# A change to a kernel

A Trainium2 kernel in raw Bass. Each change is traced through the code before it is run; then its result is given, and at the end why.

## The inputs

From the reference program:

~~~python
kernel_name = 'mk_cond_seq_d2_seqx_r4_29a394'
~~~

The reference program's inputs, by name, type and shape:

~~~text
x: float32 [16, 256, 256]
cond_2048: float32 [16, 512]
mask_BxSx1_fk1: float32 [16, 256, 1]
mask_BxS_ik0: int32 [16, 256]
L0_cond_ln_w: float32 [256]
L0_cond_ln_b: float32 [256]
L0_cond_Wq: float32 [256, 256]
L0_cond_bq: float32 [256]
L0_cond_Wk: float32 [256, 256]
L0_cond_bk: float32 [256]
L0_cond_Wv: float32 [256, 256]
L0_cond_bv: float32 [256]
L0_cond_W_emb: float32 [512, 512]
L0_cond_b_emb: float32 [512]
L0_cond_ln2_w: float32 [256]
L0_cond_ln2_b: float32 [256]
L0_cond_W_out: float32 [256, 256]
L0_cond_b_out: float32 [256]
L1_cond_norm_scale: float32 [256]
L1_cond_norm_bias: float32 [256]
L1_cond_Wq: float32 [256, 256]
L1_cond_bq: float32 [256]
L1_cond_Wk: float32 [256, 256]
L1_cond_bk: float32 [256]
L1_cond_Wv: float32 [256, 256]
L1_cond_bv: float32 [256]
L1_cond_film_emb_W: float32 [512, 512]
L1_cond_film_emb_b: float32 [512]
L1_cond_film_norm_scale: float32 [256]
L1_cond_film_norm_bias: float32 [256]
L1_cond_film_out_W: float32 [256, 256]
L1_cond_film_out_b: float32 [256]
~~~

## The kernel

This version passes the check below. Parts that the changes do not touch are left out, as marked.

~~~python
from contextlib import ExitStack
import concourse.bass as bass
from concourse import mybir
P = 128
ACT = mybir.ActivationFunctionType
ALU = mybir.AluOpType
F32 = mybir.dt.float32
F16 = mybir.dt.float16
I32 = mybir.dt.int32
AX_X = mybir.AxisListType.X
EPS = 1e-5
Z_SCALE = 256.0
W_SCALE = 64.0
G_SCALE = 64.0
QKV_SCALE = Z_SCALE * W_SCALE
G = 32
OUT_SCALE = G_SCALE * W_SCALE * 2.0
MASK0 = 1.0e6
MASK1 = 1.0e30
BIG = 3.0e38
COLUMNS = 14
class Item:
    def __init__(self, index, sequences, layers):
        self.index = index
        self.parity = index % 2
        self.exists = 0 <= index < sequences * layers
        self.layer = index // sequences
        self.sequence = index - self.layer * sequences
        self.first_two = index < 2
        self.starts_layer = index % sequences == 0
def two_layers(nc, x, cond_t, mask0_row, mask1_row, mask0_col, mask1_col, identity, indicators,
               columns, rows, w_in, w_emb, w_out, out):
    B, S, D = x.shape
    L = w_in.shape[0]
    TE = w_emb.shape[1]
    T, C, EC = S // P, D // P, TE // P
    DH = (32, 16)
    HEADS = [D // d for d in DH]
    HC = [P // d for d in DH]
    N = T * D
    W = 3 * D
    LAST = B * L
    SCALE_ON_DVE, SHIFT_ON_DVE = LAST - 2, LAST - 2
# ... lines 44 to 50 stand in the diff
    x_dram = x.rearrange("b (t p) f -> p b t f", p=P)
    out_dram = out.rearrange("b (t p) f -> p b t f", p=P)
    mask_dram = nc.dram_tensor("mask_rows", (L, B, S), F32, kind="Internal").ap()
    film_dram = nc.dram_tensor("film_rows", (L, 4 * B, P), F32, kind="Internal").ap()
    ctx = ExitStack()
    with ctx:
        def sb(name, shape, dt=F32):
            return ctx.enter_context(nc.sbuf_tensor(name, shape, dt))
        def pair(name, shape, dt=F32):
            return [sb(f"{name}{i}", shape, dt) for i in range(2)]
        def bank(name, banks=1):
            return ctx.enter_context(nc.psum_tensor(name, [P, banks * BANK], F32))
        def sem(name):
            return ctx.enter_context(nc.semaphore(name))
        x_all = sb("x_all", [P, B * N])
        ident = sb("ident", [P, P])
        head_ind = sb("head_ind", [P, sum(HC)])
        block_mask = [None, sb("block_mask1", [P, P])]
        col = sb("col", [P, L * COLUMNS])
        w_raw = [sb(f"w_raw{l}", [P, C * W]) for l in range(L)]
        wo_raw = [sb(f"wo_raw{l}", [P, C * D]) for l in range(L)]
        bo = 2 * D
        wemb = [sb(f"wemb{l}", [P, EC * 2 * D]) for l in range(L)]
        row_b = [sb(f"row_b{l}", [P, 3 * D]) for l in range(L)]
        w_hi = [sb(f"w_hi{l}", [P, C * W], F16) for l in range(L)]
        w_lo = [sb(f"w_lo{l}", [P, C * W], F16) for l in range(L)]
        lnw = [sb(f"lnw{l}", [P, C]) for l in range(L)]
        wo_hi = [sb(f"wo_hi{l}", [P, C * D], F16) for l in range(L)]
        wo_lo = [sb(f"wo_lo{l}", [P, C * D], F16) for l in range(L)]
        fold = [sb(f"fold{l}", [P, C * P]) for l in range(L)]
        kb = [sb(f"kb{l}", [P, C * P]) for l in range(L)]
        qv_row = sb("qv_row", [P, 2 * D])
        bias_row, bias_ones = sb("bias_row", [1, 2 * D]), sb("bias_ones", [1, P])
        cond = sb("cond", [P, EC * B])
        cond_s = sb("cond_s", [P, EC * G])
        film_parts, part_sum = sb("film_parts", [P, 2 * D]), sb("part_sum", [P, B])
        cond_tanh_half = sb("cond_tanh_half", [P, EC * B])
        film = [sb(f"film{l}", [P, 4 * B]) for l in range(L)]
        film_col = [sb(f"film_col{l}", [P, 4 * B]) for l in range(L)]
        film_row = [sb(f"film_row{l}", [4 * B, P]) for l in range(L)]
        v_mask = [sb(f"v_mask{l}", [P, B * T]) for l in range(L)]
        m0c = sb("m0c", [P, B * T])
        m1c = sb("m1c", [P, B * T], I32)
        m0r = sb("m0r", [B, S])
# ... lines 95 to 153 left out
        g_turned, gt_made = map(sem, ("g_turned", "gt_made"))
# ... lines 155 to 165 left out
        y_done, y_rsum_ready, y_n_ready, y_bn, y_stats_ready = map(
            sem, ("y_done", "y_rsum_ready", "y_n_ready", "y_bn", "y_stats_ready"))
# ... lines 168 to 171 left out
        x_plus_ready, o_done, x_new, out_out = map(sem, ("x_plus_ready", "o_done", "x_new", "out_out"))
        block = ctx.enter_context(nc.Block())
        def item(front, back):
            return Item(front - back, B, L)
        def at(j):
            return Item(j, B, L)
        def do(operation, a, *rest):
            if a.exists:
                operation(a, *rest)
# ... lines 181 to 206 left out
        def out_bank(a):
            late = (ps_eo[:, :], ps_k[:, :], ps_eq[:, :], ps_y[:, 0:BANK], ps_y[:, BANK:2 * BANK])
            return late[(a.index - LAST_OUTS) % len(late)] if a.index >= LAST_OUTS else ps_eo[:, :]
# ... lines 210 to 214 left out
        def _(sp):
# ... lines 216 to 271 left out
            def turn_g_high(a):
                j, p = a.index, a.parity
                sp.wait_ge(g_hi_ready, j + 1)
                if not a.first_two:
                    sp.wait_ge(o_done, j - 1)
                sp.dma_start_transpose(gt_hi[p][:, :].rearrange("p (m r) -> p m r", r=P), g_hi[p][:, :])\
                  .then_inc(gt_hi_in[p], 16)
            def turn_g_low(a):
                j, p = a.index, a.parity
                sp.wait_ge(g_lo_ready, j + 1)
                if not a.first_two:
                    sp.wait_ge(o_done, j - 1)
                sp.dma_start_transpose(gt_lo[p][:, :].rearrange("p (m r) -> p m r", r=P), g_lo[p][:, :])\
                  .then_inc(gt_lo_in[p], 16)
            def store(a):
                if a.layer == L - 1:
                    sp.wait_ge(x_new, a.index + 1)
                    sp.dma_start(out_dram[:, a.sequence:a.sequence + 1],
                                 sequence_of(a).rearrange("p (a t f) -> p a t f", a=1, t=T)).then_inc(out_out, 16)
            def first_steps():
                load_column_terms()
                load_k_weights()
                load_masks()
                load_qv_weights()
                store_mask_rows()
                load_bias_rows()
                mask_row(at(0))
                mask_row(at(1))
                mask_row(at(2))
                mask_row(at(3))
                store_film_rows(0)
                film_rows_of(at(0))
                turn_z_low(at(4))
                turn_z_high(at(4))
                mask_row(at(4))
                film_rows_of(at(1))
                turn_z_low(at(5))
                turn_z_high(at(5))
                mask_row(at(5))
                film_rows_of(at(2))
                mask_row(at(6))
                turn_z_low(at(6))
                turn_z_high(at(6))
                turn_g_high(at(0))
                turn_g_low(at(0))
                mask_row(at(7))
                film_rows_of(at(3))
                turn_g_high(at(1))
                turn_z_low(at(7))
                turn_z_high(at(7))
                turn_g_low(at(1))
                film_rows_of(at(4))
                turn_z_low(at(8))
                turn_z_high(at(8))
                mask_row(at(8))
                film_rows_of(at(5))
                turn_g_low(at(2))
                turn_g_high(at(2))
                turn_z_low(at(9))
                turn_z_high(at(9))
            def step(s):
                do(film_rows_of, item(s, 10))
                do(mask_row, item(s, 7))
# ... lines 335 to 342 stand in the diff
                store(at(25))
                store(at(26))
                store(at(27))
                store(at(28))
                store(at(29))
                store(at(30))
                store(at(31))
            first_steps()
            for s in range(16, 43):
                step(s)
            last_steps()
            sp.wait_ge(out_out, 16 * B)
        @block.scalar
        def _(act):
            def load(tile, source, sem):
                act.dma_start(tile, source).then_inc(sem, 16)
            def load_chunked(tile, source, chunks, sem):
                load(tile[:, :].rearrange("p (c n) -> p c n", c=chunks), source.rearrange("(c p) n -> p c n", p=P), sem)
            def load_sequences(first, n, sem):
                load(x_all[:, first * N:(first + n) * N].rearrange("p (a t f) -> p a t f", a=n, t=T),
                     x_dram[:, first:first + n], sem)
            def load_group(i):
                load_sequences(*X_GROUPS[i], x_in[i])
            def load_identity():
                load(ident[:, :], identity, ident_in)
            def load_indicators():
                load(head_ind[:, :], indicators, const_in)
            def exp_table():
                act.wait_ge(consts_made, 1)
                nc.scalar.activation(act_first[:, :], neg_half[:, :], ACT.Exp)
            def load_embedding(l, c):
                load(wemb[l][:, c * 2 * D:(c + 1) * 2 * D], w_emb[l, c * P:(c + 1) * P, :], wemb_in[l])
            def load_out_weights(l):
                load_chunked(wo_raw[l], w_out[l], C, wo_in[l])
            def load_in_weights(l):
                load_chunked(w_raw[l], w_in[l], C, wqv_in[l])
            def load_rows(l):
                load(row_b[l][:, :], rows[l].partition_broadcast(P), rows_in[l])
            def load_cond():
                load(cond[:, :], cond_t, cond_in)
                load(m0c[:, :], mask0_col, cond_in)
                load(m1c[:, :], mask1_col, cond_in)
            def cond_half_tanh():
                act.wait_ge(cond_in, 48)
                nc.scalar.activation(cond_tanh_half[:, :], cond[:, :], ACT.Tanh, scale=0.5).then_inc(cond_tanh, 1)
            def k_weights_high(l):
                for c in range(C):
                    act.wait_ge(wk_full, C * l + c + 1)
                    w = slice(c * W, c * W + D)
                    nc.scalar.activation(w_hi[l][:, w], w_raw[l][:, w], ACT.Copy).then_inc(wk_high, 1)
            def qv_weights_high(l):
                for c in range(C):
                    act.wait_ge(wqv_full, C * l + c + 1)
                    w = slice(c * W + D, (c + 1) * W)
                    nc.scalar.activation(w_hi[l][:, w], w_raw[l][:, w], ACT.Copy).then_inc(wqv_high, 1)
            def out_weights_high(l):
                act.wait_ge(wo_in[l], 16)
                nc.scalar.activation(wo_hi[l][:, :], wo_raw[l][:, :], ACT.Copy, scale=W_SCALE).then_inc(wo_hi_made, 1)
            def film_parts_copy(l):
                act.wait_ge(film_parts_done, l + 1)
                if l:
                    act.wait_ge(film_done, l)
                nc.scalar.activation(film_parts[:, :], film_part_rows, ACT.Copy).then_inc(film_parts_in, 1)
            def film_rows(l):
                act.wait_ge(film_turned_done, l + 1)
                nc.scalar.activation(film_row[l][:, :], film_turned, ACT.Copy).then_inc(film_row_ready, 1)
            def x_normalise(a):
                j, p = a.index, a.parity
                act.wait_ge(x_shift_ready, j + 1)
                if not a.first_two:
                    act.wait_ge(*z_read(j - 2))
                for t in range(T):
                    last = nc.scalar.activation(part(z[p], t), part(sequence_of(a), t), ACT.Identity,
                                                scale=x_rstd[p][:, t:t + 1], bias=x_shift[p][:, t:t + 1])
                last.then_inc(z_ready, 1)
            def z_high(a):
                j, p = a.index, a.parity
                act.wait_ge(z_ready, j + 1)
                if j - 2 >= EARLY:
                    act.wait_ge(zt_hi_in[p], z_landed(j - 2))
                    act.wait_ge(*z_read(j - 2))
                nc.scalar.activation(z_hi[p][:, :], z[p][:, :], ACT.Identity, bias=z_plus[:, 0:1]).then_inc(z_hi_ready, 1)
            def turned_z_high(a):
                j, p = a.index, a.parity
                act.wait_ge(z_turned, j + 1)
                if not a.first_two:
                    act.wait_ge(k_done, j - 1)
                    for t in range(T):
# ... lines 431 to 437 stand in the diff
                act.wait_ge(k_neg_ready, j + 1)
                if not a.first_two:
                    act.wait_ge(ekr_done, j - 1)
                    act.wait_ge(k_rsum_ready, j - 1)
                for c in range(C):
                    last = nc.scalar.activation(part(ek[p], c), part(k_neg[p], c), ACT.Exp, scale=-1.0,
                                                bias=k_neg_max[p][:, c:c + 1], accum_out=k_sum[p][:, c:c + 1])
                last.then_inc(ek_ready, 1)
            def scale_exp_k(a):
                if a.layer == 1:
                    j, p = a.index, a.parity
                    act.wait_ge(k_rsum_ready, j + 1)
                    for c in range(C):
                        last = nc.scalar.activation(part(ek[p], c), part(ek[p], c), ACT.Copy, scale=k_rsum[p][:, c:c + 1])
                    last.then_inc(ek_scaled, 1)
            def exp_k_turned(a):
                j, p = a.index, a.parity
                act.wait_ge(ekr_done, j + 1)
                if not a.first_two:
                    act.wait_ge(att_done, j - 1)
                nc.scalar.activation(ek_row[p][:, :], ps_eo[:, :], ACT.Copy).then_inc(ek_row_ready, 1)
            def v_masked(a, t):
                j, p = a.index, a.parity
                act.wait_ge(qv_done[t], j + 1)
                if a.index == 0:
                    act.wait_ge(vmask_made, 1)
                if not a.first_two:
                    act.wait_ge(att_done, j - 1)
                m = t * B + a.sequence
                nc.scalar.activation(part(v[p], t), ps_qv[:, t * BANK + D:(t + 1) * BANK], ACT.Copy,
                                     scale=v_mask[a.layer][:, m:m + 1]).then_inc(v_ready[t], 1)
            def exp_q(a):
                j, p = a.index, a.parity
                act.wait_ge(q_sub_ready, j + 1)
                if not a.first_two:
                    act.wait_ge(eqt_done, j - 1)
                nc.scalar.activation(eq[p][:, :], q_sub[p][:, :], ACT.Exp, scale=1.0 / QKV_SCALE).then_inc(eq_ready, 1)
            def exp_q_turned(a):
                j, p = a.index, a.parity
                act.wait_ge(eqt_done, j + 1)
                if not a.first_two:
                    act.wait_ge(y_done, j - 1)
                nc.scalar.activation(eq_t[p][:, :], ps_eq[:, :], ACT.Copy).then_inc(eq_t_ready, 1)
            def half_tanh(a):
# ... lines 482 to 485 left out
                elif j <= LATE:
# ... lines 487 to 490 left out
            def g_high(a):
                j, p = a.index, a.parity
                act.wait_ge(g_ready, j + 1)
                if not a.first_two:
                    act.wait_ge(gt_hi_in[p], 8 * (j - p))
                    act.wait_ge(g_lo_ready, j - 1)
                nc.scalar.activation(g_hi[p][:, :], ps_g[:, :], ACT.Copy, scale=G_SCALE).then_inc(g_hi_ready, 1)
            def first_steps():
# ... lines 499 to 568 left out
                g_high(at(0))
# ... lines 570 to 578 left out
                g_high(at(1))
# ... lines 580 to 591 left out
                g_high(at(2))
# ... lines 593 to 598 left out
            def step(s):
                do(exp_q, item(s, 6))
                if s == 17:
                    qv_weights_high(1)
                do(half_tanh, item(s, 9))
                do(v_masked, item(s, 5), 1)
                do(scale_exp_k, item(s, 5))
                if s == 15:
                    film_parts_copy(1)
                do(exp_q_turned, item(s, 6))
                if s == 19:
                    film_rows(1)
                do(g_high, item(s, 9))
                do(x_normalise, item(s, 2))
                do(z_high, item(s, 2))
                do(exp_k_turned, item(s, 5))
                do(exp_k, item(s, 4))
                do(v_masked, item(s, 4), 0)
                if s == 16:
                    k_weights_high(1)
                if s == 12:
                    out_weights_high(1)
            def last_steps():
                exp_q(at(28))
                half_tanh(at(25))
                v_masked(at(29), 1)
                g_high(at(25))
                exp_q_turned(at(28))
                scale_exp_k(at(29))
                exp_k_turned(at(29))
                exp_k(at(30))
                half_tanh(at(26))
                v_masked(at(30), 0)
                exp_q(at(29))
                v_masked(at(30), 1)
                scale_exp_k(at(30))
                g_high(at(26))
                exp_q_turned(at(29))
                exp_q(at(30))
                half_tanh(at(27))
                exp_k(at(31))
                exp_q_turned(at(30))
                exp_k_turned(at(30))
                scale_exp_k(at(31))
                v_masked(at(31), 1)
                v_masked(at(31), 0)
                exp_k_turned(at(31))
# ... lines 646 to 655 stand in the diff
                turned_g(at(31))
            first_steps()
            for s in range(12, 34):
                step(s)
            last_steps()
        @block.gpsimd
        def _(pool):
            pool.wait_ge(consts_made, 1)
            def indicators_in_place():
                pool.wait_ge(const_in, 16)
                first = 0
                for l in range(L):
                    for p in range(2):
                        sums = att_e[l][p][:, :].rearrange("p (c h e) -> p c h e", c=C, e=DH[l] + 1)[:, :, :, DH[l]]
                        for c in range(C):
                            last = pool.tensor_copy(sums[:, c, :], head_ind[:, first:first + HC[l]])
                    first += HC[l]
                last.then_inc(ind_made, 1)
            def k_weights_low(l):
                for c in range(C):
                    pool.wait_ge(wk_high, C * l + c + 1)
                    w = slice(c * W, c * W + D)
                    last = pool.tensor_tensor(w_lo[l][:, w], w_raw[l][:, w], w_hi[l][:, w], ALU.subtract)
                last.then_inc(wk_ready[l], 1)
            def qv_weights_low(l):
                for c in range(C):
                    pool.wait_ge(wqv_high, C * l + c + 1)
                    w = slice(c * W + D, (c + 1) * W)
                    last = pool.tensor_tensor(w_lo[l][:, w], w_raw[l][:, w], w_hi[l][:, w], ALU.subtract)
                last.then_inc(wqv_ready[l], 1)
            def x_variance(a):
                if a.index >= X_VAR_ON_DVE:
                    j = a.index
                    pool.wait_ge(x_stats_ready, j + 1)
                    pool.wait_ge(x_rstd_ready, j - 1)
                    x_variance_of(a, pool).then_inc(x_ve_ready, 1)
            def x_power(a):
                j, p = a.index, a.parity
                pool.wait_ge(*varied(j))
                if not a.first_two:
                    pool.wait_ge(z_ready, j - 1)
                pool.tensor_tensor(x_rstd[p][:, :], x_ve[p][:, :], neg_half[:, :], ALU.pow).then_inc(x_rstd_ready, 1)
            def y_power(a):
                j, p = a.index, a.parity
                pool.wait_ge(y_ve_ready, j + 1)
                if not a.first_two:
# ... lines 702 to 834 left out
        def _(dve):
# ... lines 836 to 929 left out
            def x_statistics(a):
# ... lines 931 to 933 left out
                if a.layer == 1:
                    dve.wait_ge(x_new, j - B + 1)
# ... lines 936 to 1042 left out
            def y_sums(a):
                _, sums, r = y_views(a)
                if not a.first_two:
                    dve.wait_ge(y_n_ready, a.index - 1)
                dve.wait_ge(y_done, a.index + 1)
                vec.reciprocal(r, sums).then_inc(y_rsum_ready, 1)
            def y_divide(a):
# ... lines 1050 to 1055 left out
                vec.tensor_tensor(y_n[p][:, :].rearrange("p (t h d) -> p t h d", t=T, d=DH[l]), y,
                                  r.unsqueeze(3).to_broadcast([P, T, HEADS[l], DH[l]]), ALU.mult).then_inc(y_n_ready, 1)
            def y_statistics(a):
                j, p = a.index, a.parity
                dve.wait_ge(y_n_ready, j + 1)
# ... lines 1061 to 1100 left out
            def gate(a):
                j, p = a.index, a.parity
                dve.wait_ge(th_ready, j + 1)
                g = z[p][:, :] if j >= LATE else ps_g[:, :]
                if j - 2 >= LATE:
                    dve.wait_ge(g_turned, j - LATE - 1)
                vec.scalar_tensor_tensor(g, ps_g[:, :], 1.0, h[p][:, :], ALU.add, ALU.mult).then_inc(g_ready, 1)
            def g_low(a):
                j, p = a.index, a.parity
                dve.wait_ge(g_hi_ready, j + 1)
                if not a.first_two:
                    dve.wait_ge(gt_lo_in[p], 8 * (j - p))
                vec.scalar_tensor_tensor(g_lo[p][:, :], ps_g[:, :], G_SCALE, g_hi[p][:, :], ALU.mult, ALU.subtract)\
                   .then_inc(g_lo_ready, 1)
            def residual(a):
                j, p = a.index, a.parity
                dve.wait_ge(o_done, j + 1)
                dve.wait_ge(x_plus_ready, j + 1)
                vec.scalar_tensor_tensor(sequence_of(a), out_bank(a), 1.0 / OUT_SCALE, sequence_of(a),
                                         ALU.mult, ALU.add).then_inc(x_new, 1)
            constants()
            def first_steps():
# ... lines 1123 to 1214 left out
                g_low(at(0))
# ... lines 1216 to 1224 left out
                g_low(at(1))
# ... lines 1226 to 1236 left out
                z_low(at(8))
                k_sums(at(6))
                y_aggregate(at(4))
            def step(s):
                do(att_scale, item(s, 5))
                do(y_variance, item(s, 6))
                if s > B + 4:
                    do(x_offset, item(s, 1))
                if s == 8:
                    k_weights(1)
                if s == 22:
                    out_weights_low(1)
                if s == 16:
                    film_columns(1)
                do(gate, item(s, 8))
                do(q_maximum, item(s, 4))
                if s <= B + 4:
                    do(x_offset, item(s, 1))
                if s == 8:
                    qv_bias_row(1)
                do(residual, item(s, 10))
                do(q_shift, item(s, 4))
                do(g_low, item(s, 8))
                do(k_shift, item(s, 3))
                do(y_sums, item(s, 5))
                do(x_statistics, item(s, 0))
                do(y_divide, item(s, 5))
                do(x_aggregate, item(s, 0))
                do(y_statistics, item(s, 5))
                if s == 9:
                    qv_weights(1)
                do(k_sums, item(s, 3))
                do(y_aggregate, item(s, 5))
                do(z_low, item(s, 1))
            def last_steps():
                y_variance(at(29))
                gate(at(27))
                q_maximum(at(31))
                att_scale(at(30))
                q_shift(at(31))
                g_low(at(27))
                residual(at(25))
                att_scale(at(31))
# ... lines 1280 to 1286 stand in the diff
                y_aggregate(at(30))
                y_divide(at(31))
                y_variance(at(30))
                film_scale(at(30))
                y_statistics(at(31))
                gate(at(29))
                y_aggregate(at(31))
# ... lines 1294 to 1300 stand in the diff
                residual(at(28))
                gate(at(31))
                residual(at(29))
                residual(at(30))
                residual(at(31))
            first_steps()
            for s in range(10, 35):
                step(s)
            last_steps()
        @block.tensor
        def _(pe):
            mm, turn = nc.tensor.matmul, nc.tensor.transpose
            PARTS_BEFORE_QV_ROWS = (0, 1)
            Y_BEFORE_PARTS = (0, 9)
            FILMS_BEFORE_K_ROWS = (0, 1)
            TURNS_BEFORE_K_ROWS = (0, 1)
            K_ROWS_BEFORE_FILM = (1, 2)
            TURNS_BEFORE_FILM = (0, 1)
            FILMS_BEFORE_TURN = (1, 2)
            K_ROWS_BEFORE_TURN = (1, 2)
            Y_BEFORE_K_ROWS = (0, 3)
            Y_BEFORE_QV_ROWS = (0, 3)
            Y_BEFORE_FILM = (0, 11)
            Y_BEFORE_TURN = (0, 13)
            def k_weight_rows(l):
                pe.wait_ge(wk_in[0] if l == 0 else wqv_in[l], 16)
                pe.wait_ge(fold_ready, l + 1)
                if l == 0:
                    pe.wait_ge(ident_in, 16)
                else:
                    pe.wait_ge(wk_full, C * l)
                if FILMS_BEFORE_K_ROWS[l]:
                    pe.wait_ge(film_made, FILMS_BEFORE_K_ROWS[l])
                if TURNS_BEFORE_K_ROWS[l]:
                    pe.wait_ge(film_row_ready, TURNS_BEFORE_K_ROWS[l])
                if Y_BEFORE_K_ROWS[l]:
                    pe.wait_ge(y_n_ready, Y_BEFORE_K_ROWS[l])
                for c in range(C):
                    mm(k_weight_row, part(fold[l], c, P), w_raw[l][:, c * W:c * W + D], start=(c == 0), stop=False)
                for d in range(C):
                    last = mm(part(k_weight_row, d, P), part(kb[l], d, P), ident[:, :], start=False, stop=(d == C - 1))
                last.then_inc(k_rows_done, 1)
            def qv_weight_rows(l):
                pe.wait_ge(wqv_in[l], 16)
# ... lines 1345 to 1349 left out
                if Y_BEFORE_QV_ROWS[l]:
                    pe.wait_ge(y_n_ready, Y_BEFORE_QV_ROWS[l])
# ... lines 1352 to 1359 left out
            def film_products(l):
# ... lines 1361 to 1368 left out
                if Y_BEFORE_PARTS[l]:
                    pe.wait_ge(y_n_ready, Y_BEFORE_PARTS[l])
                for c in range(EC):
                    last = mm(film_part_rows[c * G:(c + 1) * G], cond_s[:, c * G:(c + 1) * G],
                              wemb[l][:, c * 2 * D:(c + 1) * 2 * D], start=True, stop=True, tile_position=(0, c * G))
                last.then_inc(film_parts_done, 1)
            def film_part_sums(l):
                pe.wait_ge(film_parts_in, l + 1)
                pe.wait_ge(part_sum_made, 1)
                if K_ROWS_BEFORE_FILM[l]:
                    pe.wait_ge(wk_full, C * K_ROWS_BEFORE_FILM[l])
                if TURNS_BEFORE_FILM[l]:
                    pe.wait_ge(film_row_ready, TURNS_BEFORE_FILM[l])
                elif l:
                    pe.wait_ge(film_made, l)
                if Y_BEFORE_FILM[l]:
                    pe.wait_ge(y_n_ready, Y_BEFORE_FILM[l])
                for e in range(2 * C):
                    last = mm(film_sums[:, e * B:(e + 1) * B], film_parts[:, e * P:(e + 1) * P], part_sum[:, :],
                              start=True, stop=True)
                last.then_inc(film_done, 1)
            def turn_film(l):
                pe.wait_ge(film_col_ready, l + 1)
                if l == 0:
                    pe.wait_ge(ident_in, 16)
                if FILMS_BEFORE_TURN[l]:
                    pe.wait_ge(film_made, FILMS_BEFORE_TURN[l])
                if K_ROWS_BEFORE_TURN[l]:
                    pe.wait_ge(wk_full, C * K_ROWS_BEFORE_TURN[l])
                if Y_BEFORE_TURN[l]:
                    pe.wait_ge(y_n_ready, Y_BEFORE_TURN[l])
                turn(film_turned, film_col[l][:, :], ident[:, :]).then_inc(film_turned_done, 1)
            def turn_z(a):
                j, p = a.index, a.parity
                pe.wait_ge(z_ready, j + 1)
                if j == 0:
                    pe.wait_ge(ident_in, 16)
                else:
                    pe.wait_ge(zt_lo_made, j)
                for t in range(T):
                    for c in range(C):
                        n = t * D + c * P
                        last = turn(ps_g[:, n:n + P], z[p][:, n:n + P], ident[:, :])
                last.then_inc(z_turned, 1)
            def turn_g(a):
                j, p = a.index, a.parity
                pe.wait_ge(g_ready, j + 1)
                if j - 2 < LATE:
# ... lines 1417 to 1422 stand in the diff
                        last = turn(turned_g_bank(a)[:, n:n + P], z[p][:, n:n + P], ident[:, :])
                last.then_inc(g_turned, 1)
            def wait_for_turned_z(a):
                j, p = a.index, a.parity
                if j < EARLY:
                    pe.wait_ge(zt_hi_made, j + 1)
                    pe.wait_ge(zt_lo_made, j + 1)
                else:
                    pe.wait_ge(zt_hi_in[p], z_landed(j))
                    pe.wait_ge(zt_lo_in[p], z_landed(j))
            def project_k(a):
                j, p, l = a.index, a.parity, a.layer
                wait_for_turned_z(a)
                if a.starts_layer:
                    pe.wait_ge(wk_ready[l], 1)
                if j > 0:
                    pe.wait_ge(k_neg_ready, j)
                for d in range(C):
                    n = 0
                    for c in range(C):
                        for w, zz in ((w_hi, zt_hi), (w_hi, zt_lo), (w_lo, zt_hi)):
                            last = mm(part(ps_k, d).rearrange("p (t s) -> p t s", t=T),
                                      w[l][:, c * W + d * P:c * W + (d + 1) * P],
                                      zz[p][:, :].rearrange("p (t c s) -> p t c s", t=T, c=C)[:, :, c, :],
                                      start=(n == 0), stop=(n == 3 * C - 1))
                            n += 1
                last.then_inc(k_done, 1)
            def project_qv(a, t):
                j, p, l = a.index, a.parity, a.layer
                wait_for_turned_z(a)
                if a.starts_layer:
                    pe.wait_ge(wqv_ready[l], 1)
                if j > 0:
                    pe.wait_ge(q_sub_ready, j)
                n = 0
                for c in range(C):
                    for zz, w in ((zt_hi, w_hi), (zt_hi, w_lo), (zt_lo, w_hi)):
                        last = mm(part(ps_qv, t, BANK), zz[p][:, (t * C + c) * P:(t * C + c + 1) * P],
                                  w[l][:, c * W + D:(c + 1) * W], start=(n == 0), stop=(n == 3 * C - 1))
                        n += 1
                last.then_inc(qv_done[t], 1)
            def turn_exp_k(a, bank_before):
                j, p = a.index, a.parity
                if a.layer == 0:
                    pe.wait_ge(ek_ready, j + 1)
                else:
                    pe.wait_ge(ek_scaled, j - B + 1)
                if bank_before.exists:
                    pe.wait_ge(x_new, bank_before.index + 1)
                elif j > 0:
                    pe.wait_ge(ek_row_ready, j)
                for t in range(T):
                    for c in range(C):
                        last = turn(ps_eo[:, t * D + c * P:t * D + (c + 1) * P],
                                    ek[p][:, c * S + t * P:c * S + (t + 1) * P], ident[:, :])
                last.then_inc(ekr_done, 1)
            def out_products(a):
                j, p, l = a.index, a.parity, a.layer
                pe.wait_ge(gt_hi_in[p], 8 * (j - p) + 16)
                pe.wait_ge(gt_lo_in[p], 8 * (j - p) + 16)
                for t in range(T):
                    n = 0
                    for c in range(C):
                        for gg, w in ((gt_hi, wo_hi), (gt_hi, wo_lo), (gt_lo, wo_hi)):
                            last = mm(part(out_bank(a), t), gg[p][:, (t * C + c) * P:(t * C + c + 1) * P], part(w[l], c),
                                      start=(n == 0), stop=(n == 3 * C - 1))
                            n += 1
                last.then_inc(o_done, 1)
            def project_out(a, bank_before):
                j, l = a.index, a.layer
                if a.starts_layer:
                    pe.wait_ge(wo_ready, l + 1)
                if bank_before.exists:
                    pe.wait_ge(ek_row_ready, bank_before.index + 1)
                else:
                    pe.wait_ge(x_new, j)
                out_products(a)
            def project_last_out(a):
                j, l = a.index, a.layer
                late = j - LAST_OUTS
                if late == 0:
# ... lines 1504 to 1519 stand in the diff
                                  start=(c == 0), stop=(c == C - 1))
                last.then_inc(o_done, 1)
            def turn_exp_q(a, bank_before):
                j, p = a.index, a.parity
                pe.wait_ge(eq_ready, j + 1)
                if bank_before.exists:
                    pe.wait_ge(att_e_ready, bank_before.index + 1)
                elif j > 0:
                    pe.wait_ge(eq_t_ready, j)
                for c in range(C):
                    for t in range(T):
                        last = turn(ps_eq[:, c * S + t * P:c * S + (t + 1) * P],
                                    eq[p][:, t * D + c * P:t * D + (c + 1) * P], ident[:, :])
                last.then_inc(eqt_done, 1)
            def attend(a, bank_before):
                j, p, l = a.index, a.parity, a.layer
                pe.wait_ge(ek_row_ready, j + 1)
                for t in range(T):
                    pe.wait_ge(v_ready[t], j + 1)
                if bank_before.exists:
                    pe.wait_ge(eq_t_ready, bank_before.index + 1)
                elif j > 0:
                    pe.wait_ge(att_e_ready, j)
                left, right = (ek_row, v) if l == 0 else (v, ek_row)
                for c in range(C):
                    for t in range(T):
                        for u in range(P // G):
                            tile = slice(t * D + c * P + u * G, t * D + c * P + (u + 1) * G)
                            last = mm(ps_eq[u * G:(u + 1) * G, c * G:(c + 1) * G], left[p][:, tile], right[p][:, tile],
                                      start=(t == 0), stop=(t == T - 1), tile_position=(0, u * G))
                last.then_inc(att_done, 1)
            def attention_out(a):
                j, p, l = a.index, a.parity, a.layer
                E = HC[l] * (DH[l] + 1)
                pe.wait_ge(eq_t_ready, j + 1)
                pe.wait_ge(att_e_ready, j + 1)
                if j == 0:
                    pe.wait_ge(ind_made, 1)
                else:
                    pe.wait_ge(y_n_ready, j)
                for n in range(L):
                    if j == Y_BEFORE_K_ROWS[n]:
                        pe.wait_ge(wk_full, C * (n + 1))
# ... lines 1563 to 1641 left out
                attention_out(at(6))
                turn_exp_k(at(7), at(1))
                project_qv(at(8), 0)
                project_qv(at(8), 1)
                attend(at(7), at(6))
                project_out(at(2), at(7))
                turn_exp_q(at(7), at(7))
                project_k(at(9))
                attention_out(at(7))
                turn_exp_k(at(8), at(2))
                project_qv(at(9), 0)
                project_out(at(3), at(8))
                attend(at(8), at(7))
                project_qv(at(9), 1)
                turn_exp_q(at(8), at(8))
            def step(s):
                do(project_k, item(s, 3))
                do(attention_out, item(s, 5))
                do(turn_exp_k, item(s, 4), item(s, 10))
                do(project_qv, item(s, 3), 0)
                if s == 17:
                    turn_film(1)
                if s == 15:
                    film_part_sums(1)
                do(attend, item(s, 4), item(s, 5))
                do(project_qv, item(s, 3), 1)
                if s == 13:
                    film_products(1)
                do(project_out, item(s, 9), item(s, 4))
                do(turn_exp_q, item(s, 4), item(s, 4))
            def last_steps():
                project_k(at(31))
                attention_out(at(29))
                turn_exp_k(at(30), at(24))
                turn_exp_q(at(30), at(-1))
                project_qv(at(31), 1)
                project_qv(at(31), 0)
                turn_exp_k(at(31), at(-1))
                attend(at(30), at(30))
                project_last_out(at(25))
                attend(at(31), at(-1))
                attention_out(at(30))
                turn_exp_q(at(31), at(31))
# ... lines 1685 to 1693 stand in the diff
            first_steps()
            for s in range(13, 34):
                step(s)
            last_steps()
def kernel(**inputs):
    import numpy as np
    import concourse.bacc as bacc
    from concourse.bass_utils import run_bass_kernel_spmd as run
    f = {n: np.asarray(a) for n, a in inputs.items()}
    P, B, S = 128, f["x"].shape[0], f["x"].shape[1]
    names = [dict(lw="L0_cond_ln_w", lb="L0_cond_ln_b", q="L0_cond_Wq", bq="L0_cond_bq", k="L0_cond_Wk", bk="L0_cond_bk",
                  v="L0_cond_Wv", bv="L0_cond_bv", e="L0_cond_W_emb", be="L0_cond_b_emb", l2w="L0_cond_ln2_w",
                  l2b="L0_cond_ln2_b", o="L0_cond_W_out", bo="L0_cond_b_out"),
             dict(lw="L1_cond_norm_scale", lb="L1_cond_norm_bias", q="L1_cond_Wq", bq="L1_cond_bq", k="L1_cond_Wk",
                  bk="L1_cond_bk", v="L1_cond_Wv", bv="L1_cond_bv", e="L1_cond_film_emb_W", be="L1_cond_film_emb_b",
                  l2w="L1_cond_film_norm_scale", l2b="L1_cond_film_norm_bias", o="L1_cond_film_out_W",
                  bo="L1_cond_film_out_b")]
    def column(a):
        return a.reshape(-1, P).T
    def head_indicators():
        return np.concatenate([np.arange(P)[:, None] // d == np.arange(P // d)[None, :] for d in (32, 16)], 1)
    arrays = {
        "x": f["x"],
        "cond_t": f["cond_2048"].T.reshape(-1, P, B).transpose(1, 0, 2).reshape(P, -1),
        "mask0_row": f["mask_BxSx1_fk1"].reshape(B, S),
        "mask1_row": f["mask_BxS_ik0"],
        "mask0_col": f["mask_BxSx1_fk1"].reshape(B, S // P, P).transpose(2, 1, 0).reshape(P, -1),
        "mask1_col": f["mask_BxS_ik0"].reshape(B, S // P, P).transpose(2, 1, 0).reshape(P, -1),
        "identity": np.eye(P, dtype=np.float32),
        "indicators": head_indicators().astype(np.float32),
        "columns": np.concatenate([np.concatenate([column(f[n[i]]) for i in ("lw", "lb", "bk", "be", "l2w", "l2b")], 1)
                                   for n in names], 1),
        "rows": np.stack([np.concatenate([f[n[i]] for i in ("bq", "bv", "bo")]) for n in names]),
        "w_in": np.stack([np.concatenate([f[n[i]] for i in ("k", "q", "v")], 1) for n in names]),
        "w_emb": np.stack([f[n["e"]] for n in names]),
        "w_out": np.stack([f[n["o"]] for n in names]),
    }
    arrays = {n: np.ascontiguousarray(a) for n, a in arrays.items()}
    nc = bacc.Bacc("TRN2", target_bir_lowering=False, num_devices=1)
    aps = {n: nc.dram_tensor(f"in_{n}", a.shape, mybir.dt.from_np(a.dtype), kind="ExternalInput").ap()
           for n, a in arrays.items()}
    out = nc.dram_tensor("out_0", f["x"].shape, F32, kind="ExternalOutput").ap()
    two_layers(nc, out=out, **aps)
    r = run(nc, [{f"in_{n}": a for n, a in arrays.items()}], core_ids=[0])
    return r.results[0]["out_0"]
~~~

## The check

Each version is built for the chip and then run in the instruction-level simulator with its race detector on. The run must end, and the outputs must be finite and agree with the reference within bounds. A version can fail by a data race, a semaphore race, a deadlock, NaN or inf, wrong values, a read of memory that it has not written, or a refusal by the build. The simulator fills memory that was never written with NaN and refuses most reads of bytes that still belong to an earlier tile.

## Change 1, to the kernel above

~~~diff
--- before.py
+++ after.py
@@ -44,7 +44,7 @@
     LAST_OUTS = LAST - 7
     X_VAR_ON_DVE = 4
     EARLY = 4
-    LATE = LAST - 2
+    LATE = LAST - 4
     X_GROUPS = tuple((i, 1) for i in range(4)) + tuple((i, 2) for i in range(4, B, 2))
     BANK = 512
     assert T == 2 and C == 2 and L == 2
@@ -335,8 +335,9 @@
                 if s == 24:
                     store_film_rows(1)
                 do(store, item(s, 18))
-                do(turn_g_high, item(s, 13))
-                do(turn_g_low, item(s, 13))
+                if s - 13 < LATE:
+                    do(turn_g_high, item(s, 13))
+                    do(turn_g_low, item(s, 13))
                 do(turn_z_high, item(s, 6))
                 do(turn_z_low, item(s, 6))
             def last_steps():
@@ -431,7 +432,10 @@
                         act.wait_ge(qv_done[t], j - 1)
                 nc.scalar.activation(zt_hi[p][:, :], ps_g[:, :], ACT.Identity, bias=z_plus[:, 0:1]).then_inc(zt_hi_made, 1)
             def turned_g(a):
-                act.wait_ge(g_turned, a.index - LATE + 1)
+                j = a.index
+                act.wait_ge(g_turned, j - LATE + 1)
+                if j - 2 >= LATE:
+                    act.wait_ge(o_done, j - 1)
                 nc.scalar.activation(gt[a.parity], turned_g_bank(a), ACT.Copy, scale=G_SCALE * W_SCALE).then_inc(gt_made, 1)
             def exp_k(a):
                 j, p = a.index, a.parity
@@ -646,10 +650,10 @@
                 g_high(at(27))
                 half_tanh(at(28))
                 exp_q(at(31))
-                g_high(at(28))
+                turned_g(at(28))
                 exp_q_turned(at(31))
                 half_tanh(at(29))
-                g_high(at(29))
+                turned_g(at(29))
                 half_tanh(at(30))
                 half_tanh(at(31))
                 turned_g(at(30))
@@ -1280,7 +1284,6 @@
                 gate(at(28))
                 y_sums(at(30))
                 y_divide(at(30))
-                g_low(at(28))
                 y_statistics(at(30))
                 residual(at(26))
                 y_sums(at(31))
@@ -1294,7 +1297,6 @@
                 residual(at(27))
                 y_variance(at(31))
                 film_scale(at(31))
-                g_low(at(29))
                 film_shift(at(30))
                 gate(at(30))
                 film_shift(at(31))
@@ -1417,6 +1419,8 @@
                     pe.wait_ge(q_sub_ready, LAST)
                     for t in range(T):
                         pe.wait_ge(v_ready[t], LAST)
+                else:
+                    pe.wait_ge(gt_made, j - LATE - 1)
                 for t in range(T):
                     for c in range(C):
                         n = t * D + c * P
@@ -1504,16 +1508,17 @@
                     pe.wait_ge(ek_row_ready, LAST)
                 elif late == 1:
                     pe.wait_ge(k_neg_ready, LAST)
-                elif late == 2:
+                else:
                     pe.wait_ge(att_e_ready, LAST)
                     pe.wait_ge(eq_t_ready, LAST)
-                else:
-                    pe.wait_ge(y_n_ready, LAST)
                 out_products(a)
             def project_turned_out(a):
                 j, p, l = a.index, a.parity, a.layer
                 pe.wait_ge(gt_made, j - LATE + 1)
-                pe.wait_ge(x_new, j - 4)
+                if j - 5 >= LAST_OUTS:
+                    pe.wait_ge(x_new, j - 4)
+                else:
+                    pe.wait_ge(y_n_ready, LAST)
                 for t in range(T):
                     for c in range(C):
                         last = mm(part(out_bank(a), t), gt[p][:, (t * C + c) * P:(t * C + c + 1) * P], part(wo_raw[l], c, D),
@@ -1685,9 +1690,11 @@
                 project_last_out(at(26))
                 attention_out(at(31))
                 project_last_out(at(27))
-                project_last_out(at(28))
+                turn_g(at(28))
+                project_turned_out(at(28))
                 turn_g(at(30))
-                project_last_out(at(29))
+                turn_g(at(29))
+                project_turned_out(at(29))
                 turn_g(at(31))
                 project_turned_out(at(30))
                 project_turned_out(at(31))
~~~

### Trace

**Step 1. The hunks in order.** `store(at(31))` and `sp.wait_ge(out_out, 16 * B)` go with L = 2 and B = 16, so LAST = 32 and LAST_OUTS = 25.
- `LATE` moves from 30 to 28. It steers `gate`, `turn_g`, `turned_g`, `half_tanh` and the `gt_made`/`g_turned` counts.
- SP step: `turn_g_high`/`turn_g_low` are skipped for items 28 and up.
- `turned_g`: adds an `o_done` wait for j >= 30.
- ACT last steps: `g_high(28)` and `g_high(29)` become `turned_g(28)` and `turned_g(29)`.
- DVE last steps: `g_low(28)` and `g_low(29)` are removed.
- `turn_g`: a new else branch waits on `gt_made`.
- `project_last_out`: the late == 3 case goes. `project_turned_out`: `x_new` wait or `y_n_ready` wait.
- PE last steps: `project_last_out(28)` and `(29)` become `turn_g` plus `project_turned_out`, with `turn_g(30)` left between items 28 and 29.

**Step 2. SP.** The loop `range(16, 43)` reaches item 42 - 13 = 29. Items 28 and 29 are now skipped, and `g_hi_ready`/`g_lo_ready` now end at 28. Item 27 waits `g_hi_ready` >= 28 and `o_done` >= 26. The second is met by item 25's product if `o_done` counts items in order, and PE issues 25, 26, 27, 28 in order. SP has no wait left on a removed increment among the printed lines. The remaining users of `gt_hi_in[p]`, namely `g_high(27)`, `g_low(27)` and `out_products` up to 27, do not go past the issued transposes. No fault here.

**Step 3. Banks of the late outputs.** `late[(a.index - LAST_OUTS) % 5]` gives 25 `ps_eo`, 26 `ps_k`, 27 `ps_eq`, 28 and 29 the two halves of `ps_y`, 30 `ps_eo`, 31 `ps_k`. For 28 and 29, `j - 5` is 23 and 24, below 25, so `y_n_ready` >= 32 protects `ps_y`. For 30, `x_new` >= 26 means residual(25) has read `ps_eo`; for 31, `x_new` >= 27 covers residual(26) and `ps_k`. These reuses are ordered. Which bank `turned_g_bank` returns is left out.

**Step 4. The new ACT order against the PE order.** ACT runs, in the last steps:
`half_tanh(28)`, `exp_q(31)`, `turned_g(28)`, `exp_q_turned(31)`, `half_tanh(29)`, `turned_g(29)`, `half_tanh(30)`, `half_tanh(31)`, `turned_g(30)`.
PE runs:
`turn_exp_q(31)`, then lines that include `project_last_out(26)`, `attention_out(31)`, `project_last_out(27)`, `turn_g(28)`, `project_turned_out(28)`, `turn_g(30)`, `turn_g(29)`.

Question: can `turned_g(28)` get past its wait? It executes `act.wait_ge(g_turned, j - LATE + 1)`, which is `g_turned` >= 1. The only printed increment is `last.then_inc(g_turned, 1)` in `turn_g`. The first `turn_g` call in PE's stream is `turn_g(28)`; earlier items never use it, since before the change the first was item 30.

PE reaches `turn_g(28)` only after `attention_out(31)`, which holds `pe.wait_ge(eq_t_ready, j + 1)`, so `eq_t_ready` >= 32. Its 32nd increment comes from `exp_q_turned(31)`, which is `nc.scalar.activation(eq_t[p][:, :], ps_eq[:, :], ACT.Copy).then_inc(eq_t_ready, 1)`. That call stands after `turned_g(28)` on ACT.

The loop is therefore: ACT sits at `g_turned` >= 1, PE sits at `eq_t_ready` >= 32, and each needs the instruction behind the other's wait. With one increment per item, `eq_t_ready` stops at 31.

**Step 5. Could anything break that loop?** A wait stands in the engine's own instruction stream, and the Trainium skill describes the ScalarE queue as strict FIFO; TensorE's reordering only pulls weight loads ahead of matmuls, which does not carry a later transpose's increment past an unmet wait in its stream. `project_last_out(27)` has late == 2 and itself waits `eq_t_ready` >= LAST, so even a passage through `attention_out(31)` would meet the same count before `turn_g(28)`. The old `g_high(28)` in that place waited only on `g_ready` >= 29, `gt_hi_in[0]` and `g_lo_ready` >= 27, none of which needs PE to pass `attention_out(31)`. The lines left out of the kernel include no visible second source for either semaphore: the names say one item, one increment.

**Step 6. The next pair, item 29.** `turned_g(29)` waits `g_turned` >= 2. PE's second `turn_g` is item 30, not 29. `turn_g(30)` waits `g_ready` >= 31, from `gate(30)` on DVE, which waits `th_ready` >= 31. By its name and place, `half_tanh(30)` supplies that, and it stands on ACT behind `turned_g(29)`. The body of `half_tanh` is partly left out, so this second cycle leans on an unseen increment; it would block too. Had it not blocked, a count of 2 would have meant item 30's turn rather than item 29's.

**Step 7. Other engines.** `gate(28)` writes `z[0]` and its `g_ready` reaches 29, with `half_tanh(28)` ahead of `turned_g(28)` on ACT, so DVE gets that far. DVE then stops at `y_sums(31)`, which needs `y_done` >= 32 from `attention_out(31)`. SP waits for stores that need `x_new` past that point. Nothing on these engines increments `g_turned` or `eq_t_ready`.

**Step 8. Weighing.** Banks and transposes hold up, but two wait cycles stand in the last steps. The one in step 4 is met first, is independent of timing and lies wholly in printed lines: `turned_g(28)` against `attention_out(31)`. A race or a wrong value after it would never be reached. The forecast is a deadlock, with ACT, PE, DVE and SP all waiting.

Verdict before the run: it deadlocks (chance of passing: 3 in 100).

### Result

The version deadlocked.

~~~text
DeadlockException: Deadlock detected!
simulate(): machine quiescent with 7 timeline(s) still parked — deadlock:
  Core 0: ACT waits for PE, PE waits for ACT.
  Core 0: ACT is stuck at I-1849 (Activation, kernel.py:439): g_turned (Sem174) is 0 and must be >= 1. PE I-7465 (Matmult, kernel.py:1427) would add 1, but comes 24 instructions after I-7437, where PE is stuck; 3 more instructions would add to it.
  Core 0: PE is stuck at I-7437 (EventSemaphore, just before kernel.py:1578): eq_t_ready (Sem197) is 31 and must be >= 32. ACT I-1852 (Activation, kernel.py:484) would add 1, but comes 2 instructions after I-1849, where ACT is stuck.
  Core 0: SP is stuck at I-660 (DMACopy, kernel.py:289): x_new (Sem221) is 27 and must be >= 28. DVE I-4585 (TensorScalarPtr, kernel.py:1123) would add 1, but comes 19 instructions after I-4556, where DVE is stuck; 4 more instructions would add to it.
  Core 0: PL is stuck at I-2610 (EventSemaphore, just before kernel.py:707): y_ve_ready (Sem208) is 30 and must be >= 31. DVE I-4567 (TensorReduce, kernel.py:1083) would add 1, but comes 7 instructions after I-4556, where DVE is stuck; 1 more instruction would add to it.
  Core 0: DVE is stuck at I-4556 (Reciprocal, kernel.py:1052): y_done (Sem203) is 31 and must be >= 32. PE I-7441 (Matmult, kernel.py:1578) would add 1, but comes 4 instructions after I-7437, where PE is stuck.
~~~

## Trying a fix

Step 4 found this cycle: ACT I-1849 is `turned_g(28)` with `g_turned` 0 of 1, PE I-7437 lies in `attention_out(31)` with `eq_t_ready` 31 of 32. `exp_q_turned(31)` must precede `turned_g(28)`; likewise `turn_g(29)` must precede `turn_g(30)`, step 6's slip.

~~~diff
--- before.py
+++ after.py
@@ -651,6 +651,6 @@
                 half_tanh(at(28))
                 exp_q(at(31))
+                exp_q_turned(at(31))
                 turned_g(at(28))
-                exp_q_turned(at(31))
                 half_tanh(at(29))
                 turned_g(at(29))
@@ -1693,6 +1693,6 @@
                 turn_g(at(28))
                 project_turned_out(at(28))
+                turn_g(at(29))
                 turn_g(at(30))
-                turn_g(at(29))
                 project_turned_out(at(29))
                 turn_g(at(31))
~~~

ACT now supplies `eq_t_ready` 32 before it waits for `g_turned` 1, so PE can reach `turn_g(28)`. The counts 1 to 4 of `g_turned` then mean items 28 to 31, which also suits `gate(30)` and `gate(31)`. Residuals 27 to 29 find their `o_done` counts. The risk lies in left-out lines: the storage behind `gt` and `turned_g_bank`, and the waits in `half_tanh`, may not suit the earlier items. A pass is likely. Chance of passing: 83 in 100.

The patched version passed the check.

The pass confirms that the two new orders together end the deadlock; no run tested either swap alone, and the version was not run on a chip. The patch cures the fault and gives up only two orders of the change: items 28 and 29 still go through `turn_g` and `project_turned_out`. On ACT, `turned_g(28)` gives up its place ahead of `exp_q_turned(31)`, and on PE `turn_g(30)` gives up its place ahead of `turn_g(29)`. The forecast marked its doubts about left-out lines as such, and the run met none of them.

## Why change 1 failed

The deciding rule comes from the code: each engine meets its waits in stream order, so a call must not wait on another engine's work that itself waits on something queued behind that call. Before the change, ACT held `g_high(at(28))` in that place, with no `g_turned` wait, and both `turned_g` calls came after every `exp_q_turned`. The Trainium skill's page on debugging hangs lists unsatisfiable semaphore waits as a cause, so a chip would hang too (not run).

The trace in hindsight. The forecast of a deadlock was right, and step 4 decided it with the same two waits and counts that the message gives. Step 7 is borne out for DVE and SP; it and step 8 omitted Pool, which the message shows parked on `y_ve_ready`. Step 6 rested partly on the left-out body of `half_tanh`. The first run stopped before that place, and the patched version turns item 29 before item 30, so its second cycle was never met. Step 3 left open which bank `turned_g_bank` returns; the pass shows no fault there but does not name the bank. Two details are wrong without touching the verdict: step 1 speaks of the late == 3 case, but the old `else` branch served late 3 and 4, and step 2 counts `g_low(27)` among the users of `gt_hi_in[p]`, but it waits on `gt_lo_in[p]`.

To carry over. When a call in one engine's stream is replaced by one that waits on another engine, find the instruction there whose increment reaches the count waited for, and check whether it or anything ahead of it waits, directly or through a further engine, on work queued behind the new call. With a counted semaphore, also compare the order of the increments with the order of the items waited for.
